# A change to a kernel

A Trainium2 kernel in Tile for eight cores. Each change is traced through the code before it is run; then its result is given, and at the end why.

## The inputs

From the reference program:

~~~python
kernel_name = 'mk_adj_resnorm_d4_adj_r2_aa1e63'
~~~

The reference program's inputs, by name, type and shape, before any split over the cores:

~~~text
x: bfloat16 [2048, 256]
adj: bfloat16 [2048, 2048]
L0_gnn_W: bfloat16 [8, 256, 32]
L0_gnn_b: bfloat16 [8, 32]
L1_gnn_W: bfloat16 [256, 1024]
L1_gnn_a: bfloat16 [4, 512, 1]
L2_gnn_W1: bfloat16 [512, 256]
L2_gnn_b1: bfloat16 [256]
L2_gnn_W2: bfloat16 [512, 256]
L2_gnn_b2: bfloat16 [256]
L3_gnn_W: bfloat16 [256, 256]
~~~

## The kernel

This version passes the check below.

~~~python
from contextlib import contextmanager
import concourse.bass as bass
from concourse import mybir
from concourse.libnrt import ArmIdentity
from concourse.masks import make_identity
from concourse.replica_groups import get_dma_mask_from_physical
BF = mybir.dt.bfloat16
F32 = mybir.dt.float32
ACTF = mybir.ActivationFunctionType
ALU = mybir.AluOpType
ENG = mybir.EngineType
CL = 20.0
LEAD = 2
DVE_TT = (15,)
WM = (15, 0, 4, 13)
def input_shard_spec():
    return {"adj": (("core_a", "core_b", "hbm"), None)}
def rank_address(arm, rank):
    logical = arm.logical - arm.logical % 8 + rank
    return next(ArmIdentity(k, n=128).pa for k in range(128) if ArmIdentity(k, n=128).logical == logical)
def kernel(tc, ins, outs):
    nc = tc.nc
    out = outs[0]
    groups = [list(range(8))]
    x, adj = ins["x"], ins["adj"]
    W0, b0 = ins["L0_gnn_W"], ins["L0_gnn_b"]
    W1, a1 = ins["L1_gnn_W"], ins["L1_gnn_a"]
    W2a, b2a, W2b, b2b = ins["L2_gnn_W1"], ins["L2_gnn_b1"], ins["L2_gnn_W2"], ins["L2_gnn_b2"]
    W3 = ins["L3_gnn_W"]
    with tc.sbuf_pool(name="sb", bufs=1) as sb, tc.sbuf_pool(name="wk", bufs=2) as wk, \
            tc.psum_pool(name="ps", bufs=1) as ps, \
            tc.manual_schedule(engines={ENG.PE, ENG.DVE, ENG.Activation, ENG.Pool}):
        def bank_a(shape, dt=F32):
            return ps.tile(shape, dt, name="pa", tag="a", bufs=4)
        def bank_t(shape, dt=BF):
            return ps.tile(shape, dt, name="pt", tag="t", bufs=2)
        def bank_y(shape=(128, 256)):
            return ps.tile(list(shape), F32, name="py", tag="y", bufs=2)
        a16 = sb.tile([16, 128], BF, name="a16")
        W1_sb = [sb.tile([128, 1024], BF, name=f"W1_sb{k}") for k in range(2)]
        adj_sb = [sb.tile([128, 2, 512], BF, name=f"adj_sb{g}") for g in range(4)]
        x_all = [sb.tile([128, 2, 2, 256], BF, name=f"x_all{g}") for g in range(4)]
        x_own = sb.tile([128, 2, 256], BF, name="x_own")
        W0_sb = [sb.tile([128, 8, 32], BF, name=f"W0_sb{k}") for k in range(2)]
        bias = sb.tile([128, 3, 256], BF, name="bias")
        nc.gpsimd.memset(bias[:], 0.0)
        W2a_sb = sb.tile([128, 4, 256], BF, name="W2a_sb")
        W2b_sb = sb.tile([128, 4, 256], BF, name="W2b_sb")
        W3_sb = sb.tile([128, 2, 256], BF, name="W3_sb")
        adjv = adj[:, :].rearrange("(p b) j -> p b j", b=2)
        xv = x[:, :].rearrange("(r p f) d -> p r f d", r=8, p=128)
        nc.sync.dma_start(out=a16[:], in_=a1[:, :, :].flatten().rearrange("(q d) -> q d", d=128))
        pid = nc.sync.partition_id()
        for g in range(4):
            nc.sync.dma_start(out=adj_sb[g][:], in_=adjv[:, :, g * 512:(g + 1) * 512])
        for g in range(4):
            if g == 2:
                for kc in range(2):
                    nc.sync.dma_start(out=W1_sb[kc][:], in_=W1[kc * 128:(kc + 1) * 128, :])
            if g == 3:
                for kc in range(2):
                    nc.sync.dma_start(out=W0_sb[kc][:], in_=W0[:, kc * 128:(kc + 1) * 128, :].rearrange("h k e -> k h e"))
            nc.sync.dma_start(out=x_all[g][:], in_=xv[:, 2 * g:2 * g + 2])
            if g == 0:
                for n, bsrc in enumerate((b0[:, :].flatten(), b2a[:], b2b[:])):
                    nc.sync.dma_start(out=bias[0:1, n], in_=bsrc.unsqueeze(0))
        nc.sync.dma_start(out=x_own[:], in_=x[bass.ds(pid * 256, 256), :].rearrange("(p f) d -> p f d", f=2))
        nc.scalar.preload_act_table_set("natural_log_exp_and_others")
        ident = sb.tile([128, 128], BF, name="ident")
        make_identity(nc, ident[:])
        junk = sb.tile([128, 512], BF, name="junk")
        nc.vector.memset(junk[:], 0.0)
        ones = sb.tile([128, 128], BF, name="ones")
        nc.vector.memset(ones[:], 1.0)
        eps = sb.tile([128, 1], F32, name="eps")
        nc.vector.memset(eps[:], 1e-5)
        nm256 = sb.tile([128, 128], BF, name="nm256")
        nc.vector.memset(nm256[:], -1.0 / 256)
        one1 = sb.tile([128, 1], F32, name="one1")
        nc.vector.memset(one1[:], 1.0)
        identp = sb.tile([128, 2, 256], BF, name="identp")
        nc.gpsimd.memset(identp[:], 0.0)
        for b in range(2):
            nc.gpsimd.tensor_copy(identp[:, b, b * 128:(b + 1) * 128], ident[:])
        X1 = [sb.tile([128, 142], F32, name=f"X1own{b}") for b in range(2)]
        X1b = [X1[b][:].bitcast(BF) for b in range(2)]
        x1 = [X1b[b][:, 0:256] for b in range(2)]
        E1f = [sb.tile([128, 8, 142], F32, name=f"E1_{b}") for b in range(2)]
        E1 = [E1f[b][:].bitcast(BF) for b in range(2)]
        XH = sb.tile([128, 3, 2, 131], F32, name="XH")
        XHb = XH[:].bitcast(BF)
        EH32 = [None] + [sb.tile([128, 8, 2, 131], F32, name=f"EH{h}") for h in range(1, 4)]
        EH = [None] + [EH32[h][:].bitcast(BF) for h in range(1, 4)]
        nc.gpsimd.memset(XHb[:, :, :, 256:258], 0.0)
        for b in range(2):
            nc.gpsimd.memset(X1[b][:], 0.0)
            nc.gpsimd.memset(X1b[b][:, 256:257], 4.0)
        e2_own = sb.tile([128, 2, 256], BF, name="e2_own")
        e3_own = sb.tile([128, 2, 256], BF, name="e3_own")
        e4_own = sb.tile([128, 2, 256], BF, name="e4_own")
        o_own = sb.tile([128, 2, 256], BF, name="o_own")
        E2 = [sb.tile([128, 8, 256], BF, name=f"E2_{b}") for b in range(2)]
        E3 = [sb.tile([128, 8, 256], BF, name=f"E3_{b}") for b in range(2)]
        E4 = [sb.tile([128, 8, 256], BF, name=f"E4_{b}") for b in range(2)]
        EO = [sb.tile([128, 8, 256], BF, name=f"EO_{b}") for b in range(2)]
        for b in range(2):
            nc.gpsimd.memset(EO[b][:], 0.0)
        adjT = sb.tile([128, 16, 2, 128], BF, name="adjT")
        eaT = [[sb.tile([128, 4, 256], BF, name=f"eaT{f}_{q}") for q in range(2)] for f in range(2)]
        def warm(n, width=256, early=False):
            pt = bank_y() if early else bank_t([128, 512], F32)
            for _ in range(n):
                nc.tensor.matmul(pt[:, 0:width], lhsT=junk[:, 0:128], rhs=junk[:, 0:width], start=True, stop=True)
        def agg_mm(accs, src, n, c, extra):
            for dc in range(2):
                nc.tensor.matmul(accs[dc][:], lhsT=src[:, dc * 128:(dc + 1) * 128],
                                 rhs=adjT[:, c].rearrange("p a i -> p (a i)"),
                                 start=(n == 0 and not extra), stop=(n == 15))
        def evac_agg(accs):
            res = wk.tile([128, 2, 256], BF, name="aggT0", bufs=1)
            nc.scalar.copy(res[:, 0], accs[0][:])
            nc.vector.tensor_copy(res[:, 1], accs[1][:])
            return res
        def agg_half(accs, E, f, b, first, rows=range(8)):
            for r in rows:
                for dc in range(2):
                    nc.tensor.matmul(accs[b][dc][:], lhsT=E[f][:, r, dc * 128:(dc + 1) * 128], rhs=adjT[:, 2 * r + f, b],
                                     start=(first and f == 0 and r == 0), stop=(f == 1 and r == 7))
        def stats(src):
            st = wk.tile([128, 6], F32, name="st", bufs=4)
            mv = wk.tile([128, 2], F32, name="mv", bufs=4)
            nc.vector.bn_stats(st[:], src)
            nc.vector.bn_aggr(mv[:], st[:])
            return mv
        def rsq(mv, scale=1.0, bias=None):
            rs = wk.tile([128, 1], F32, name="rs", bufs=4)
            nc.scalar.activation(rs[:], mv[:, 1:2], ACTF.Abs_reciprocal_sqrt, scale=scale, bias=eps[:] if bias is None else bias)
            return rs
        def ln_apply(dst, src, mv, rs):
            nc.vector.tensor_scalar(dst, src, mv[:, 0:1], rs[:], ALU.subtract, ALU.mult)
        def transpose_own(dst, src, b):
            pt = bank_t([128, 2, 128])
            for dc in range(2):
                nc.tensor.transpose(pt[:, dc], src[:, b, dc * 128:(dc + 1) * 128], ident[:])
            nc.vector.tensor_copy(dst[:, :, b * 128:(b + 1) * 128], pt[:])
        def adj_tr(g):
            pt = bank_t([128, 4, 2, 128])
            for c in range(4):
                r, f = (4 * g + c) // 2, c % 2
                for b in range(2):
                    nc.tensor.transpose(pt[:, c, b], adj_sb[g][:, b, (r % 2) * 256 + f:(r % 2) * 256 + 256:2], ident[:])
            nc.vector.tensor_copy(adjT[:, 4 * g:4 * g + 4], pt[:])
            for f in range(2):
                nc.scalar.activation(eaT[f][g // 2][:, 2 * (g % 2):2 * (g % 2) + 2],
                                     adjT[:, 4 * g + f:4 * g + 4:2].rearrange("p r a i -> p r (a i)"), ACTF.Exp)
        accs = [bank_a([128, 256]) for _ in range(2)]
        def agg0(g):
            for c in range(4 * g, 4 * g + 4):
                agg_mm(accs, x_all[g][:, (c // 2) % 2, c % 2], c, c, False)
        warm(12, early=True)
        for g in range(4):
            adj_tr(g)
            if g < 2:
                warm(2, early=True)
        aT = sb.tile([128, 16], BF, name="aT")
        bT = sb.tile([128, 2], F32, name="bT")
        pt = bank_t([128, 16])
        nc.tensor.transpose(pt[:], a16[:], ident[0:16, 0:16])
        nc.vector.tensor_copy(aT[:], pt[:])
        agg0(0)
        pt = bank_t([128, 2, 128])
        for dc in range(2):
            nc.tensor.transpose(pt[:, dc], bias[:, 0, dc * 128:(dc + 1) * 128], ident[:])
        nc.vector.tensor_copy(bT[:], pt[:, :, 0])
        agg0(1)
        W1T = sb.tile([128, 2, 8, 128], BF, name="W1T")
        for kc in range(2):
            pt = bank_t([128, 8, 128])
            for q in range(8):
                nc.tensor.transpose(pt[:, q], W1_sb[kc][:, q * 128:(q + 1) * 128], ident[:])
            (nc.vector.tensor_copy if kc else nc.scalar.copy)(W1T[:, kc], pt[:])
        pw = bank_a([128, 2, 4, 2])
        pm = bank_t([128, 8], F32)
        Wa = sb.tile([128, 2, 8], BF, name="Wa")
        Wac = sb.tile([128, 2, 8], BF, name="Wac")
        def wa_mm():
            for kc in range(2):
                for h in range(4):
                    for dc in range(2):
                        nc.tensor.matmul(pw[:, kc, h], lhsT=W1T[:, kc, 2 * h + dc],
                                         rhs=aT[:, 4 * h + dc:4 * h + 4:2], start=(dc == 0), stop=(dc == 1))
            nc.vector.tensor_copy(Wa[:].rearrange("p c (s h) -> p c s h", s=2), pw[:].rearrange("p c h s -> p c s h"))
        W0f = [W0_sb[kc][:].rearrange("p h e -> p (h e)") for kc in range(2)]
        W0T = sb.tile([128, 2, 2, 128], BF, name="W0T")
        Wz = sb.tile([128, 2, 8], BF, name="Wz")
        xbT = sb.tile([128, 2, 256], BF, name="xbT")
        agg0(2)
        wa_mm()
        pt = bank_t([128, 2, 2, 128])
        for kc in range(2):
            for dc in range(2):
                nc.tensor.transpose(pt[:, dc, kc], W0f[kc][:, dc * 128:(dc + 1) * 128], ident[:])
        nc.scalar.copy(W0T[:], pt[:])
        for kc in range(2):
            nc.tensor.matmul(pm[:], lhsT=nm256[:], rhs=Wa[:, kc], start=(kc == 0), stop=(kc == 1))
        for kc in range(2):
            nc.vector.tensor_tensor(Wac[:, kc], Wa[:, kc], pm[:], ALU.add)
        agg0(3)
        aggT = evac_agg(accs)
        pz = bank_a([128, 2, 8])
        for kc in range(2):
            for dc in range(2):
                nc.tensor.matmul(pz[:, kc], lhsT=W0T[:, dc, kc], rhs=Wac[:, dc], start=(dc == 0), stop=(dc == 1))
        ptx = bank_t([128, 2, 2, 128])
        for dc in range(2):
            for b in range(2):
                nc.tensor.transpose(ptx[:, dc, b], x_own[:, b, dc * 128:(dc + 1) * 128], ident[:])
        nc.vector.tensor_copy(Wz[:], pz[:])
        for dc in range(2):
            nc.scalar.activation(xbT[:, dc], ptx[:, dc].rearrange("p b i -> p (b i)"), ACTF.Identity, bias=bT[:, dc:dc + 1])
        ys = [bank_y() for _ in range(2)]
        for b in range(2):
            nc.tensor.matmul(ys[b][:], lhsT=ident[:], rhs=x_own[:, b], start=True, stop=False)
            nc.tensor.matmul(ys[b][:], lhsT=ones[:], rhs=bias[:, 0], start=False, stop=False)
            for kc in range(2):
                nc.tensor.matmul(ys[b][:], lhsT=aggT[:, kc, b * 128:(b + 1) * 128], rhs=W0f[kc], start=False, stop=(kc == 1))
        psd = bank_a([128, 2, 8])
        for b in range(2):
            rows = slice(b * 128, (b + 1) * 128)
            for kc in range(2):
                nc.tensor.matmul(psd[:, b], lhsT=aggT[:, kc, rows], rhs=Wz[:, kc], start=(kc == 0), stop=False)
            for dc in range(2):
                nc.tensor.matmul(psd[:, b], lhsT=xbT[:, dc, rows], rhs=Wac[:, dc], start=False, stop=(dc == 1))
        sdc = sb.tile([128, 2, 8], F32, name="sdc")
        sdr = [X1[b][:, 130:138] for b in range(2)]
        vp = [X1[b][:, 138:142] for b in range(2)]
        shl = sb.tile([128, 2, 2, 4], BF, name="shl")
        x1T = sb.tile([128, 2, 256], BF, name="x1T")
        r_bc = sb.tile([128, 4, 256], BF, name="r_bc")
        s_bc = sb.tile([128, 4, 256], F32, name="s_bc")
        dl = sb.tile([128, 2, 8], F32, name="dl")
        dl01 = sb.tile([128, 2, 8], F32, name="dl01")
        nmr = sb.tile([128, 1], F32, name="nmr")
        with tc.collective(replica_groups=groups, shared_outs=[t[:] for t in (*E1f, *EH32[1:])], sems=5) as cc:
            def send(k, dst, src):
                inc = cc.remote_dma_broadcast_einops(dst, src, remote_sem=cc.sems[k], repeat="R p f -> S p R f")
                cc.wait_inc(cc.sems[k], inc, acquire=[dst])
            stt = []
            for b in range(2):
                st = wk.tile([128, 6], F32, name="st", bufs=4)
                mv = wk.tile([128, 2], F32, name="mv", bufs=4)
                nc.vector.bn_stats(st[:], ys[b][:])
                nc.vector.bn_aggr(mv[:], st[:])
                stt.append([mv, wk.tile([128, 1], F32, name="lv", bufs=4), wk.tile([128, 1], F32, name="rs", bufs=4)])
            def rstd(b):
                mv, lv, rs = stt[b]
                nc.scalar.activation(lv[:], mv[:, 1:2], ACTF.Ln, bias=eps[:])
                nc.scalar.activation(rs[:], lv[:], ACTF.Exp, scale=-0.5)
            rstd(0)
            rstd(1)
            def x1_apply(b):
                mv, lv, rs = stt[b]
                if b == 0:
                    nc.vector.tensor_scalar(x1[0], ys[0][:], mv[:, 0:1], rs[:], ALU.subtract, ALU.mult)
                else:
                    nc.scalar.activation(x1[1], ys[1][:], ACTF.Identity, bias=nmr[:], scale=rs[:])
            for b in range(2):
                mv, lv, rs = stt[b]
                nc.vector.tensor_scalar(sdr[b], psd[:, b], rs[:], None, ALU.mult)
                if b == 1:
                    nc.vector.tensor_scalar(nmr[:], mv[:, 0:1], rs[:], -1.0, ALU.mult, ALU.mult)
                nc.vector.tensor_scalar(sdc[:, b], sdr[b], CL, -CL, ALU.min, ALU.max)
                nc.scalar.activation(X1[b][:, 129:130], sdc[:, b, 4:5], ACTF.Exp)
                nc.scalar.activation(vp[b], sdc[:, b, 4:8], ACTF.Exp, scale=0.01)
                x1_apply(b)
                send(b, E1f[b][:], X1[b][:])
            nc.vector.tensor_copy(shl[:, :, 0], sdc[:, :, 0:4])
            nc.vector.tensor_tensor(shl[:, :, 1], sdc[:, :, 0:4], shl[:, :, 0], ALU.subtract)
            warm(16)
            def s_rows(hp):
                pr = bank_y((128, 2, 256)) if hp else bank_a([128, 2, 256])
                for hh in range(2):
                    for b in range(2):
                        for lo in range(2):
                            nc.tensor.matmul(pr[:, hh, b * 128:(b + 1) * 128],
                                             lhsT=shl[:, b, lo, 2 * hp + hh:2 * hp + hh + 1].to_broadcast([128, 128]),
                                             rhs=ident[:], start=(lo == 0), stop=(lo == 1))
                nc.scalar.activation(r_bc[:, 2 * hp:2 * hp + 2], pr[:], ACTF.Exp, scale=0.99)
                return pr
            def head_rows(h):
                for b in range(2):
                    ph = bank_y() if h > 1 else bank_a([128, 256])
                    for dc in range(2):
                        nc.tensor.matmul(ph[:], lhsT=x1T[:, dc, b * 128:(b + 1) * 128],
                                         rhs=W1_sb[dc][:, h * 256:(h + 1) * 256], start=(dc == 0), stop=(dc == 1))
                    nc.scalar.activation(XHb[:, h - 1, b, 0:256], ph[:], ACTF.Copy, scale=vp[b][:, h:h + 1])
                send(1 + h, EH32[h][:].rearrange("p r f c -> p r (f c)"), XH[:, h - 1].rearrange("p f c -> p (f c)"))
            pr = s_rows(0)
            for b in range(2):
                pt = bank_t([128, 2, 128])
                for dc in range(2):
                    nc.tensor.transpose(pt[:, dc], x1[b][:, dc * 128:(dc + 1) * 128], ident[:])
                nc.vector.tensor_copy(x1T[:, :, b * 128:(b + 1) * 128], pt[:])
            for b in range(2):
                nc.vector.tensor_copy(XH[:, :, b, 130:131], sdc[:, b, 5:8].unsqueeze(2))
                nc.vector.tensor_scalar(XHb[:, :, b, 256:257], vp[b][:, 1:4].unsqueeze(2), 4.0, None, ALU.mult)
                nc.scalar.activation(XH[:, :, b, 129:130], sdc[:, b, 5:8].unsqueeze(2), ACTF.Exp, scale=0.99)
            head_rows(1)
            y1 = []
            y1p = sb.tile([128, 2, 256], F32, name="y1p")
            def y1_init():
                for b in range(2):
                    y1.append(bank_y())
                    nc.tensor.matmul(y1[b][:], lhsT=ident[:], rhs=x1[b], start=True, stop=False)
            Ps, pos, atts = {}, {}, {}
            def produce(t):
                h, g = t // 4, t % 4
                f, r0 = g // 2, (4 * g) % 8
                if t in (0, 2):
                    nc.vector.tensor_scalar(dl[:, f], E1f[f][:, :, 134], CL, -CL, ALU.min, ALU.max)
                    nc.vector.tensor_scalar(dl01[:, f], dl[:, f], 0.01, None, ALU.mult)
                P = Ps[t] = wk.tile([128, 4, 256], BF, name="P", bufs=8)
                for k in (1, 2, 3, 0):
                    r = r0 + k
                    if k == 1:
                        tmp = wk.tile([128, 256], F32, name="tmp", bufs=4)
                        if h == 0:
                            nc.scalar.activation(tmp[:], pr[:, 0] if t < 2 else s_bc[:, h], ACTF.Relu, bias=dl[:, f, r:r + 1])
                            nc.scalar.activation(P[:, k], tmp[:], ACTF.Exp, scale=0.99, bias=dl01[:, f, r:r + 1])
                        else:
                            nc.scalar.activation(tmp[:], s_bc[:, h], ACTF.Relu, bias=EH32[h][:, r, f, 130:131])
                            nc.scalar.activation(P[:, k], tmp[:], ACTF.Exp, scale=0.99)
                    elif h == 0:
                        (nc.gpsimd if (t, k) == (0, 0) else nc.vector).tensor_scalar(P[:, k], r_bc[:, h], E1f[f][:, r, 129:130], E1f[f][:, r, 138:139], ALU.mult, ALU.max)
                    else:
                        nc.vector.tensor_scalar(P[:, k], r_bc[:, h], EH32[h][:, r, f, 129:130], 1.0, ALU.mult, ALU.max)
                    if k == 3:
                        nc.vector.tensor_tensor(P[:, 2:4], P[:, 2:4], eaT[f][r0 // 4][:, 2:4], ALU.mult)
                eng = nc.vector if t in DVE_TT else nc.gpsimd
                eng.tensor_tensor(P[:, 0:2], P[:, 0:2], eaT[f][r0 // 4][:, 0:2], ALU.mult)
            def mm_units(units):
                for b in range(2):
                    for t, k in units:
                        att_mm(t, k, b)
            def att_mm(t, k, b):
                h, g = t // 4, t % 4
                f, r0 = g // 2, (4 * g) % 8
                if h not in pos:
                    pos[h] = [bank_a([128, 257]) for _ in range(2)]
                nc.tensor.matmul(pos[h][b][:], lhsT=Ps[t][:, k, b * 128:(b + 1) * 128],
                                 rhs=E1[f][:, r0 + k, 0:257] if h == 0 else EH[h][:, r0 + k, f, 0:257],
                                 start=(g == 0 and k == 2), stop=(g == 3 and k == 1))
            def recip(h, b):
                rz = wk.tile([128, 1], F32, name="rz", bufs=4)
                nc.vector.reciprocal(rz[:], pos[h][b][:, 256:257])
                return rz
            def epilogue(h):
                att = atts[h] = wk.tile([128, 2, 256], BF, name="att")
                for b in range(2):
                    rz = recip(h, b)
                    nc.scalar.activation(att[:, b], pos[h][b][:, 0:256], ACTF.Copy, scale=rz[:])
            def tail_tr():
                att = atts[0]
                attT = atts["T"] = wk.tile([128, 2, 2, 128], BF, name="attT", bufs=1)
                pt = bank_t([128, 2, 2, 128])
                for b in range(2):
                    for dc in range(2):
                        nc.tensor.transpose(pt[:, b, dc], att[:, b, dc * 128:(dc + 1) * 128], ident[:])
                nc.scalar.copy(attT[:], pt[:])
            def tail_mm(h):
                for b in range(2):
                    if h == 0:
                        for dc in range(2):
                            nc.tensor.matmul(y1[b][:], lhsT=atts["T"][:, b, dc], rhs=W1_sb[dc][:, 0:256], start=False, stop=False)
                    else:
                        nc.tensor.matmul(y1[b][:], lhsT=ident[:], rhs=atts[h][:, b], start=False, stop=(h == 2))
            for t in range(16 + LEAD):
                if t == 2:
                    nc.scalar.copy(s_bc[:, 0:2], pr[:])
                    head_rows(2)
                if t == 4:
                    pr1 = s_rows(1)
                    nc.scalar.copy(s_bc[:, 2:4], pr1[:])
                if t == 6:
                    head_rows(3)
                if t < 16:
                    produce(t)
                if t == 5:
                    for wt, src in ((W2a_sb, W2a), (W2b_sb, W2b), (W3_sb, W3)):
                        nc.gpsimd.memset(wt[:, 0, 0:2], 0.0)
                        nc.sync.dma_start(out=wt[:], in_=src[:, :].rearrange("(c k) n -> k c n", k=128))
                if t == 15:
                    nc.scalar.preload_act_table_set("abs_reciprocal_sqrt_and_small")
                c = t - LEAD
                if c >= 0:
                    if c == 15:
                        tail_mm(2)
                        mm_units([(15, 2), (15, 3), (14, 0), (14, 1), (15, 0), (15, 1)])
                    else:
                        mm_units([(c, 2), (c, 3)])
                        if c > 0:
                            mm_units([(c - 1, 0), (c - 1, 1)])
                    if c in (4, 8, 13):
                        epilogue(c // 4 - 1)
                    if c == 7:
                        tail_tr()
                    if c == 9:
                        y1_init()
                        tail_mm(0)
                    if c == 11:
                        tail_mm(1)
        y1f = sb.tile([128, 2, 256], F32, name="y1f")
        mvs, rss = [None] * 2, [None] * 2
        for b in range(2):
            nc.scalar.copy(y1p[:, b], y1[b][:])
        def last_head(b):
            rz = recip(3, b)
            nc.vector.scalar_tensor_tensor(y1f[:, b], pos[3][b][:, 0:256], rz[:], y1p[:, b], ALU.mult, ALU.add)
        def nbias(mv, rs):
            nb = wk.tile([128, 1], F32, name="nb", bufs=4)
            nc.vector.tensor_scalar(nb[:], mv[:, 0:1], rs[:], -1.0, ALU.mult, ALU.mult)
            return nb
        def own_T(dst, src, b):
            pt = bank_t([128, 2, 128])
            for dc in range(2):
                nc.tensor.transpose(pt[:, dc], src[:, b, dc * 128:(dc + 1) * 128], ident[:])
            nc.scalar.copy(dst[:, :, b * 128:(b + 1) * 128], pt[:])
        @contextmanager
        def exchange(Es, own):
            with tc.collective(replica_groups=groups, shared_outs=[o[:] for o in Es], sems=len(Es)) as cc:
                def send(b):
                    inc = cc.remote_dma_broadcast_einops(Es[b][:], own[:, b], remote_sem=cc.sems[b], repeat="R p f -> S p R f")
                    cc.wait_inc(cc.sems[b], inc, acquire=[Es[b][:]])
                yield send
        x2T = sb.tile([128, 2, 256], BF, name="x2T")
        hT = sb.tile([128, 2, 256], BF, name="hT")
        xh = sb.tile([128, 2, 256], F32, name="xh")
        y3 = sb.tile([128, 2, 256], F32, name="y3")
        x3s = sb.tile([128, 2, 256], F32, name="x3s")
        y4 = sb.tile([128, 2, 256], F32, name="y4")
        with exchange(E2, e2_own) as send:
            warm(WM[0])
            dg = bank_t([128, 2], F32)
            for b in range(2):
                for c in range(16):
                    nc.tensor.matmul(dg[:, b:b + 1], lhsT=adjT[:, c, b], rhs=ones[:, 0:1], start=(c == 0), stop=(c == 15))
            last_head(0)
            mvs[0] = stats(y1f[:, 0])
            rss[0] = rsq(mvs[0])
            ln_apply(e2_own[:, 0], y1f[:, 0], mvs[0], rss[0])
            send(0)
            last_head(1)
            mvs[1] = stats(y1f[:, 1])
            rss[1] = rsq(mvs[1])
            ln_apply(e2_own[:, 1], y1f[:, 1], mvs[1], rss[1])
            send(1)
        deg1 = sb.tile([128, 2], F32, name="deg1")
        epsd = sb.tile([128, 2], F32, name="epsd")
        sqd = sb.tile([128, 2], F32, name="sqd")
        nc.vector.tensor_scalar(deg1[:], dg[:], 1.0, None, ALU.add)
        nc.vector.tensor_scalar(epsd[:], deg1[:], 1e-5, None, ALU.mult)
        nc.scalar.activation(sqd[:], deg1[:], ACTF.Abs_reciprocal_sqrt)
        nc.vector.tensor_tensor(sqd[:], sqd[:], deg1[:], ALU.mult)
        def conv(E, own, ownT, W, nb, warms, after, act_evac=False, after2=None):
            accs = [[bank_a([128, 128]) for _ in range(2)] for _ in range(2)]
            ys = [bank_y() for _ in range(2)]
            own_T(ownT, own, 0)
            warm(warms)
            def fin(b):
                res = wk.tile([128, 2, 128], BF, name="aggT")
                nc.scalar.copy(res[:, 0], accs[b][0][:])
                (nc.scalar.copy if act_evac and b else nc.vector.tensor_copy)(res[:, 1], accs[b][1][:])
                for dc in range(2):
                    nc.tensor.matmul(ys[b][:], lhsT=res[:, dc], rhs=W[:, 2 + dc], start=False, stop=(dc == 1))
            agg_half(accs, E, 0, 0, True)
            own_T(ownT, own, 1)
            for b in range(2):
                nc.tensor.matmul(ys[b][:], lhsT=ones[:], rhs=bias[:, nb], start=True, stop=False)
                for dc in range(2):
                    nc.tensor.matmul(ys[b][:], lhsT=ownT[:, dc, b * 128:(b + 1) * 128], rhs=W[:, dc], start=False, stop=False)
            agg_half(accs, E, 0, 1, True)
            agg_half(accs, E, 1, 0, True)
            agg_half(accs, E, 1, 1, True, range(4))
            fin(0)
            after(0, ys[0])
            agg_half(accs, E, 1, 1, True, range(4, 8))
            fin(1)
            if after2:
                after2(0)
            after(1, ys[1])
            if after2:
                after2(1)
        with exchange(E3, e3_own) as send:
            def after(b, y):
                if b == 0:
                    nc.scalar.activation(e3_own[:, b], y[:], ACTF.Relu)
                else:
                    nc.vector.tensor_scalar(e3_own[:, b], y[:], 0.0, None, ALU.max)
                send(b)
            conv(E2, e2_own, x2T, W2a_sb, 1, WM[1], after)
        for b in range(2):
            nc.vector.tensor_tensor(xh[:, b], e3_own[:, b], e2_own[:, b], ALU.add)
        with exchange(E4, e4_own) as send:
            def after(b, y):
                nc.vector.scalar_tensor_tensor(y3[:, b], y[:], 0.0, xh[:, b], ALU.max, ALU.add)
                mvs[b] = stats(y3[:, b])
            def after2(b):
                ln_apply(e4_own[:, b], y3[:, b], mvs[b], rsq(mvs[b], scale=deg1[:, b:b + 1], bias=epsd[:, b:b + 1]))
                send(b)
            conv(E3, e3_own, hT, W2b_sb, 2, WM[2], after, True, after2)
        for b in range(2):
            rx = wk.tile([128, 1], F32, name="rx")
            nc.vector.tensor_tensor(rx[:], rsq(mvs[b])[:], sqd[:, b:b + 1], ALU.mult)
            ln_apply(x3s[:, b], y3[:, b], mvs[b], rx)
        accs = [[bank_a([128, 128]) for _ in range(2)] for _ in range(2)]
        def own4(b):
            for dc in range(2):
                nc.tensor.matmul(accs[b][dc][:], lhsT=e4_own[:, b, dc * 128:(dc + 1) * 128], rhs=ident[:], start=True, stop=False)
        warm(WM[3])
        own4(0)
        ov = out[:, :].rearrange("(r p f) d -> p r f d", r=8, p=128)
        pieces = [(0, 0, 64), (0, 64, 128), (1, 0, 64), (1, 64, 128)]
        with tc.collective(replica_groups=groups, shared_outs=[o[:] for o in EO], sems=4) as cc:
            def to_root(b):
                for arm in tc.SwitchCoreId([ENG.Pool, ENG.SP], n=128):
                    r, root = arm.logical % 8, rank_address(arm, 0)
                    if r == 0 and b == 0:
                        cc.wait_entry_barrier(synchronizes=[EO[b][:]])
                    for k, (bb, lo, hi) in enumerate(pieces):
                        if bb != b:
                            continue
                        if r:
                            cc.remote_dma(EO[b][lo:hi, r], o_own[lo:hi, b], remote_sem=cc.sems[k], pid=root.pnc, routing_id=root.rid,
                                          dma_engine_mask=get_dma_mask_from_physical(arm.pa.phys, root.phys))
                        else:
                            inc = sum(get_dma_mask_from_physical(rank_address(arm, q).phys, root.phys).bit_count() for q in range(1, 8))
                            cc.wait_inc(cc.sems[k], inc, acquire=[EO[b][lo:hi]])
                            if lo == 0:
                                nc.sync.dma_start(out=ov[:, 0, b], in_=o_own[:, b])
                            nc.sync.dma_start(out=ov[lo:hi, 1:8, b], in_=EO[b][lo:hi, 1:8])
            def fin4(b):
                res = wk.tile([128, 2, 128], BF, name="aggT")
                nc.scalar.copy(res[:, 0], accs[b][0][:])
                (nc.scalar.copy if b else nc.vector.tensor_copy)(res[:, 1], accs[b][1][:])
                y = bank_y()
                for dc in range(2):
                    nc.tensor.matmul(y[:], lhsT=res[:, dc], rhs=W3_sb[:, dc], start=(dc == 0), stop=(dc == 1))
                return y
            def stat4(b, y):
                nc.vector.scalar_tensor_tensor(y4[:, b], y[:], 0.0, x3s[:, b], ALU.max, ALU.add)
                mvs[b] = stats(y4[:, b])
            def out4(b):
                ln_apply(o_own[:, b], y4[:, b], mvs[b], rsq(mvs[b], bias=epsd[:, b:b + 1]))
                to_root(b)
            agg_half(accs, E4, 0, 0, False)
            own4(1)
            agg_half(accs, E4, 0, 1, False)
            agg_half(accs, E4, 1, 0, False)
            agg_half(accs, E4, 1, 1, False, range(4))
            stat4(0, fin4(0))
            agg_half(accs, E4, 1, 1, False, range(4, 8))
            y = fin4(1)
            out4(0)
            stat4(1, y)
            out4(1)
~~~

## The check

Each version is built for the chip and then run in the instruction-level simulator with its race detector on. The run must end, and the outputs must be finite and agree with the reference within bounds. A version can fail by a data race, a semaphore race, a deadlock, NaN or inf, wrong values, a read of memory that it has not written, or a refusal by the build. The simulator fills memory that was never written with NaN and refuses most reads of bytes that still belong to an earlier tile. Tile gives a tile its slot at its first write; tiles of one tag take their slots in the order in which the code first writes them, while other ready work may be reordered; a deadlock over slots is found when the kernel is built.

## Change 1, to the kernel above

~~~diff
--- before.py
+++ after.py
@@ -6,6 +6,7 @@
 from concourse.replica_groups import get_dma_mask_from_physical
 BF = mybir.dt.bfloat16
 F32 = mybir.dt.float32
+I32 = mybir.dt.int32
 ACTF = mybir.ActivationFunctionType
 ALU = mybir.AluOpType
 ENG = mybir.EngineType
@@ -78,6 +79,8 @@
         nc.vector.memset(nm256[:], -1.0 / 256)
         one1 = sb.tile([128, 1], F32, name="one1")
         nc.vector.memset(one1[:], 1.0)
+        identf = sb.tile([128, 128], F32, name="identf")
+        nc.gpsimd.tensor_copy(identf[:], ident[:])
         identp = sb.tile([128, 2, 256], BF, name="identp")
         nc.gpsimd.memset(identp[:], 0.0)
         for b in range(2):
@@ -274,9 +277,13 @@
                 nc.scalar.activation(vp[b], sdc[:, b, 4:8], ACTF.Exp, scale=0.01)
                 x1_apply(b)
                 send(b, E1f[b][:], X1[b][:])
+            pe = bank_t([128, 256], F32)
             nc.vector.tensor_copy(shl[:, :, 0], sdc[:, :, 0:4])
             nc.vector.tensor_tensor(shl[:, :, 1], sdc[:, :, 0:4], shl[:, :, 0], ALU.subtract)
-            warm(16)
+            for n in range(16):
+                nc.tensor.matmul(pe[:], lhsT=ones[:], rhs=eaT[n % 2][n // 8][:, (n // 2) % 4], start=(n == 0), stop=(n == 15))
+            lnE = sb.tile([128, 256], F32, name="lnE")
+            nc.scalar.activation(lnE[:], pe[:], ACTF.Ln)
             def s_rows(hp):
                 pr = bank_y((128, 2, 256)) if hp else bank_a([128, 2, 256])
                 for hh in range(2):
@@ -313,6 +320,9 @@
                     y1.append(bank_y())
                     nc.tensor.matmul(y1[b][:], lhsT=ident[:], rhs=x1[b], start=True, stop=False)
             Ps, pos, atts = {}, {}, {}
+            big = sb.tile([128, 3], F32, name="big")
+            small = sb.tile([128, 3], BF, name="small")
+            flag = sb.tile([128, 1], I32, name="flag")
             def produce(t):
                 h, g = t // 4, t % 4
                 f, r0 = g // 2, (4 * g) % 8
@@ -389,6 +399,15 @@
                     for wt, src in ((W2a_sb, W2a), (W2b_sb, W2b), (W3_sb, W3)):
                         nc.gpsimd.memset(wt[:, 0, 0:2], 0.0)
                         nc.sync.dma_start(out=wt[:], in_=src[:, :].rearrange("(c k) n -> k c n", k=128))
+                if t == 16:
+                    for f in range(2):
+                        nc.vector.tensor_reduce(big[:, f:f + 1], E1f[f][:, :, 130:138], mybir.AxisListType.XY, ALU.max, apply_absolute_value=True)
+                    nc.vector.tensor_reduce(big[:, 2:3], lnE[:], mybir.AxisListType.X, ALU.max, apply_absolute_value=True)
+                    nc.vector.tensor_scalar(small[:], big[:], CL, None, ALU.is_le)
+                    pc = bank_t([128, 1], F32)
+                    for k in range(3):
+                        nc.tensor.matmul(pc[:], lhsT=ones[:], rhs=small[:, k:k + 1], start=(k == 0), stop=(k == 2))
+                    nc.vector.tensor_scalar(flag[:], pc[:], 384.0, None, ALU.is_lt)
                 if t == 15:
                     nc.scalar.preload_act_table_set("abs_reciprocal_sqrt_and_small")
                 c = t - LEAD
@@ -409,7 +428,47 @@
                         tail_mm(0)
                     if c == 11:
                         tail_mm(1)
+        unsafe = nc.values_load(flag[0:1, 0:1], engines=[ENG.PE, ENG.DVE, ENG.Activation], min_val=0, max_val=1)
+        fT = sb.tile([128, 16, 128], F32, name="fT")
+        fC = sb.tile([128, 16, 128], F32, name="fC")
+        fP = sb.tile([128, 16, 128], BF, name="fP")
+        fPT = sb.tile([128, 16, 128], BF, name="fPT")
+        fA = sb.tile([128, 256], BF, name="fA")
+        fAT = sb.tile([128, 2, 128], BF, name="fAT")
+        fm = sb.tile([128, 2], F32, name="fm")
+        def true_max(b):
+            nc.vector.tensor_copy(y1f[:, b], x1[b])
+            for h in range(4):
+                for n in range(16):
+                    r, f = n // 2, n % 2
+                    nc.tensor.matmul(fps[0][:, 0:128], lhsT=E1f[f][:, r, 134 + h:135 + h].to_broadcast([128, 128]), rhs=identf[:], start=True, stop=True)
+                    nc.vector.tensor_scalar(fT[:, n], fps[0][:, 0:128], sdr[b][:, h:h + 1], None, ALU.add)
+                    nc.vector.tensor_scalar(fC[:, n], fps[0][:, 0:128], CL, -CL, ALU.min, ALU.max)
+                    nc.vector.scalar_tensor_tensor(fT[:, n], fT[:, n], 0.01, fT[:, n], ALU.mult, ALU.max)
+                    nc.vector.tensor_tensor(fT[:, n], fT[:, n], adj_sb[r // 2][:, b, (r % 2) * 256 + f:(r % 2) * 256 + 256:2], ALU.add)
+                nc.vector.tensor_reduce(fm[:, 0:1], fT[:].rearrange("p n j -> p (n j)"), mybir.AxisListType.X, ALU.max)
+                nc.vector.tensor_scalar(fT[:], fT[:], fm[:, 0:1], None, ALU.subtract)
+                if h:
+                    nc.vector.scalar_tensor_tensor(fT[:], fC[:], -0.01, fT[:], ALU.mult, ALU.add)
+                nc.scalar.activation(fP[:], fT[:], ACTF.Exp)
+                for n in range(16):
+                    nc.tensor.transpose(fps[2][:, 0], fP[:, n], ident[:])
+                    nc.vector.tensor_copy(fPT[:, n], fps[2][:, 0])
+                    nc.tensor.matmul(fps[1][:, 0:257], lhsT=fPT[:, n], rhs=EH[h][:, n // 2, n % 2, 0:257] if h else E1[n % 2][:, n // 2, 0:257],
+                                     start=(n == 0), stop=(n == 15))
+                nc.vector.reciprocal(fm[:, 1:2], fps[1][:, 256:257])
+                if h:
+                    nc.vector.scalar_tensor_tensor(y1f[:, b], fps[1][:, 0:256], fm[:, 1:2], y1f[:, b], ALU.mult, ALU.add)
+                else:
+                    nc.vector.tensor_scalar(fA[:], fps[1][:, 0:256], fm[:, 1:2], None, ALU.mult)
+                    for dc in range(2):
+                        nc.tensor.transpose(fps[2][:, dc], fA[:, dc * 128:(dc + 1) * 128], ident[:])
+                    nc.vector.tensor_copy(fAT[:], fps[2][:])
+                    for dc in range(2):
+                        nc.tensor.matmul(fps[0][:], lhsT=fAT[:, dc], rhs=W1_sb[dc][:, 0:256], start=(dc == 0), stop=(dc == 1))
+                    nc.vector.tensor_tensor(y1f[:, b], fps[0][:], y1f[:, b], ALU.add)
         y1f = sb.tile([128, 2, 256], F32, name="y1f")
+        deg1 = sb.tile([128, 2], F32, name="deg1")
         mvs, rss = [None] * 2, [None] * 2
         for b in range(2):
             nc.scalar.copy(y1p[:, b], y1[b][:])
@@ -444,20 +503,24 @@
             for b in range(2):
                 for c in range(16):
                     nc.tensor.matmul(dg[:, b:b + 1], lhsT=adjT[:, c, b], rhs=ones[:, 0:1], start=(c == 0), stop=(c == 15))
+            nc.vector.tensor_scalar(deg1[:], dg[:], 1.0, None, ALU.add)
+            fps = [bank_y(), bank_y((128, 257)), bank_t([128, 2, 128])]
             last_head(0)
+            with tc.If(unsafe != 0):
+                true_max(0)
             mvs[0] = stats(y1f[:, 0])
             rss[0] = rsq(mvs[0])
             ln_apply(e2_own[:, 0], y1f[:, 0], mvs[0], rss[0])
             send(0)
             last_head(1)
+            with tc.If(unsafe != 0):
+                true_max(1)
             mvs[1] = stats(y1f[:, 1])
             rss[1] = rsq(mvs[1])
             ln_apply(e2_own[:, 1], y1f[:, 1], mvs[1], rss[1])
             send(1)
-        deg1 = sb.tile([128, 2], F32, name="deg1")
         epsd = sb.tile([128, 2], F32, name="epsd")
         sqd = sb.tile([128, 2], F32, name="sqd")
-        nc.vector.tensor_scalar(deg1[:], dg[:], 1.0, None, ALU.add)
         nc.vector.tensor_scalar(epsd[:], deg1[:], 1e-5, None, ALU.mult)
         nc.scalar.activation(sqd[:], deg1[:], ACTF.Abs_reciprocal_sqrt)
         nc.vector.tensor_tensor(sqd[:], sqd[:], deg1[:], ALU.mult)
~~~

### Trace

1. Hunks in order.
 - `I32` name.
 - `identf` [128,128] F32, a Pool copy of `ident`.
 - `warm(16)` becomes sixteen matmuls into `pe` (tag t) and an ACT `Ln` into `lnE` [128,256] F32.
 - `big`, `small`, `flag` are declared.
 - At `t == 16`: three reduces, a compare, three matmuls into `pc` (tag t), and `flag`.
 - After the loop: `values_load` on PE, DVE and Activation; seven scratch tiles; `true_max`; `deg1` declared earlier.
 - In the E2 exchange: `deg1` computed early, `fps` takes two y tiles and one t tile, and two `tc.If` blocks follow the `last_head` calls.

2. `identf`. `make_identity` writes `ident` before `nc.gpsimd.tensor_copy(identf[:], ident[:])`. Both sides are in SBUF, so Pool is a legal engine, and the dependency is tracked on the tile. This closes.

3. `pe`. For n=0 the rhs is `eaT[0][0][:, 0]`; for n=7 `eaT[1][0][:, 3]`; for n=15 `eaT[1][1][:, 3]`. Each is [128,256], and all 16 pairs (f, row) are visited once. `adj_tr` for g=0..3 wrote all four tiles: g//2 gives q, and 2*(g%2) gives rows 0:2 and 2:4. `start` is set at n=0 only, and `pe` has its bank to itself, 1024 of 2048 bytes. The sum over j of exp(adj) is positive, so `Ln` is finite. The `natural_log_exp_and_others` set, preloaded earlier, holds both exp and ln, as the Trainium skill's ScalarE page states.

4. Does `pe` block tag t? Two slots. Its predecessors are the W0 transpose tile (read by `nc.scalar.copy(W0T...)`) and `ptx` (read by the `xbT` activations). Both reads come earlier on ACT. The next t tiles are the x1 transposes, which need the slot of `ptx` and then that of `pe`; the reader of `pe` is the `lnE` activation, issued before `s_rows(0)`. No cycle is formed.

5. Reduces at `t == 16`. `E1f[f][:, :, 130:138]` is [128,8,8] F32; XY leaves [128,1]. The columns hold `sdr` from all cores. `produce` for t=0..3 already read E1f, so both sends have been acquired. `big` columns 0, 1 and 2 are all written before `small` reads them. Each `small` is 0 or 1, exact in bf16. `pc` sums 128 partitions times three columns, so 384 is the all-safe value, and `is_lt 384.0` gives 0 or 1 into I32. Output in SBUF, one PSUM input: legal for DVE.

6. Order around `pc`. DVE has finished issuing `produce(15)`, then the reduces, `small`, and a wait for `pc`. PE reaches the `pc` matmuls before the units of c=14, and has only units up to c=13 ahead, whose P tiles come from produces issued earlier on DVE, Activation and Pool. PE needs `small`, DVE needs `pc`: a straight chain, no loop. The slot comes from `tail_tr` or an x1 transpose, both read long before.

7. `values_load` reads `flag[0:1, 0:1]`, written once by DVE and never rewritten. The value exists on PE, DVE and Activation. Does any body instruction run on another engine? `true_max` uses `nc.tensor`, `nc.vector` and `nc.scalar` only, with no send and no DMA. So all three engines branch on one stored word, and Pool and SP have nothing inside. The builder's detailed treatment of an `If` within a collective is not printed; `SwitchCoreId` within one is in the kernel already.

8. Slots for `fps`. Tag y: the earlier tiles are `y1[0]`, `y1[1]`, whose last reads are the `nc.scalar.copy(y1p...)` calls, issued before. `fps[0]` and `fps[1]` take both; [128,257] F32 is 1028 bytes, one bank. Conv's `ys` are first written after the second `If`, the last user of `fps`. Tag t: warm, `dg`, `fps[2]`. `fps[2]` takes the slot of warm, which has only PE writers. Conv's `own_T` then needs the slot of `dg`: its one reader, `deg1`, now stands before both blocks. The following `own_T` or warm takes that of `fps[2]`, free after the second block. Tag a is not touched by the blocks, so `pos[3]` remains until `last_head(1)`.

9. Names. `fps`, `y1f` and `deg1` are assigned in `kernel` before any call of `true_max` or `rsq(... deg1 ...)`. The removed `deg1` computation is replaced ahead of `epsd`. If the blocks are skipped, `y1f` holds the value from `last_head`; the scratch tiles are read only where the same body wrote them.

10. Body operands. The first matmul: lhsT is a broadcast F32 column, rhs is `identf` F32, so the dtypes match; out[i,j] = d_j. n=0: r=0, f=0; n=9: r=4, f=1, adj slice `adj_sb[2][:, b, 1:256:2]`; n=15: r=7, f=1, slice 257:512:2. Each has 128 elements. `sdr[b][:, h]` adds s_i. Transposes write bf16 into `fps[2]`; DVE takes at most one PSUM input in every line; the accumulation into `fps[1]` is alone in its bank.

11. Arithmetic of the fallback. For h=0 the rhs carries 4.0 in column 256; for h>0 the rows are scaled by exp(0.01·clamped d), which `fC` times -0.01 removes. The max subtraction cancels in the quotient. `y1f` begins at `x1` and adds four heads, the same sum as `y1p` plus head 3. A taken branch would therefore also be right.

12. Activation sets. `Exp` in the body follows a preload of `abs_reciprocal_sqrt_and_small`. The ScalarE pages say that the back end puts a load before an activation that needs one and places loads per block, which covers the join before `rsq`.

13. Space, in bytes per partition. Inputs and weights 29440; constants 2816; X1, E1, XH, EH 38520; own and E2..EO 36864; adjT and eaT 16384; W1T, W0T, xbT, x1T, r_bc, s_bc, y1p, y1f 17408; x2T, hT, xh, y3, x3s, y4 10240; wk about 26432; small tiles about 700. This is about 178800. New: fT and fC 16384, fP and fPT 8192, fA and fAT 1024, identf 512, lnE 1024, in all 27136. Total about 205940 against about 212,800: roughly 6,900 bytes remain.

14. Weighing. No printed line leaves a wait unmet, an unwritten read or an illegal operand. The riskiest new access is the first write of `fps` inside a conditional block, closed by the y1p copies and by the early `deg1` read that frees the neighbouring slot. What remains is builder treatment of a block on three engines and the narrow space margin. The forecast is a pass.

Verdict before the run: it passes the check (chance of passing: 69 in 100).

### Result

The version passed the check.

## Why change 1 passed

A near version deadlocked:

~~~text
concourse.bass_interp.DeadlockException: Deadlock detected!
Tile pa_1055 (needed by I-954, BassTileConditionalBlock from kernel.py::513) is waiting for a slot of tag 'a' of pool 'ps' (bufs=4); only 1 of that tag's slots is held (by pa_805), but this control-flow block can't start until as many are free as its body uses.
If the tiles on a line above must be live at the same time, raise bufs= for their tag or give some of them another tag.
Core 0, ins I-1633, InstBNStats from kernel.py::135 deadlocked waiting for instruction I-1630, InstTensorScalarPtr from kernel.py::464 to complete in instruction I-1633
[cut]
~~~

From that version to this one (the hunks that bear on the fault; one other is left out):

~~~diff
--- before.py
+++ after.py
@@ -453,24 +452,20 @@
                     nc.vector.scalar_tensor_tensor(fT[:], fC[:], -0.01, fT[:], ALU.mult, ALU.add)
                 nc.scalar.activation(fP[:], fT[:], ACTF.Exp)
-                acc = bank_a([128, 257])
                 for n in range(16):
-                    pt = bank_t([128, 128])
-                    nc.tensor.transpose(pt[:], fP[:, n], ident[:])
-                    nc.vector.tensor_copy(fPT[:, n], pt[:])
-                    nc.tensor.matmul(acc[:], lhsT=fPT[:, n], rhs=EH[h][:, n // 2, n % 2, 0:257] if h else E1[n % 2][:, n // 2, 0:257],
+                    nc.tensor.transpose(fps[2][:, 0], fP[:, n], ident[:])
+                    nc.vector.tensor_copy(fPT[:, n], fps[2][:, 0])
+                    nc.tensor.matmul(fps[1][:, 0:257], lhsT=fPT[:, n], rhs=EH[h][:, n // 2, n % 2, 0:257] if h else E1[n % 2][:, n // 2, 0:257],
                                      start=(n == 0), stop=(n == 15))
-                nc.vector.reciprocal(fm[:, 1:2], acc[:, 256:257])
+                nc.vector.reciprocal(fm[:, 1:2], fps[1][:, 256:257])
                 if h:
-                    nc.vector.scalar_tensor_tensor(y1f[:, b], acc[:, 0:256], fm[:, 1:2], y1f[:, b], ALU.mult, ALU.add)
+                    nc.vector.scalar_tensor_tensor(y1f[:, b], fps[1][:, 0:256], fm[:, 1:2], y1f[:, b], ALU.mult, ALU.add)
                 else:
-                    nc.vector.tensor_scalar(fA[:], acc[:, 0:256], fm[:, 1:2], None, ALU.mult)
-                    pt = bank_t([128, 2, 128])
+                    nc.vector.tensor_scalar(fA[:], fps[1][:, 0:256], fm[:, 1:2], None, ALU.mult)
                     for dc in range(2):
-                        nc.tensor.transpose(pt[:, dc], fA[:, dc * 128:(dc + 1) * 128], ident[:])
-                    nc.vector.tensor_copy(fAT[:], pt[:])
-                    acc = bank_a([128, 256])
+                        nc.tensor.transpose(fps[2][:, dc], fA[:, dc * 128:(dc + 1) * 128], ident[:])
+                    nc.vector.tensor_copy(fAT[:], fps[2][:])
                     for dc in range(2):
-                        nc.tensor.matmul(acc[:], lhsT=fAT[:, dc], rhs=W1_sb[dc][:, 0:256], start=(dc == 0), stop=(dc == 1))
-                    nc.vector.tensor_tensor(y1f[:, b], acc[:], y1f[:, b], ALU.add)
+                        nc.tensor.matmul(fps[0][:], lhsT=fAT[:, dc], rhs=W1_sb[dc][:, 0:256], start=(dc == 0), stop=(dc == 1))
+                    nc.vector.tensor_tensor(y1f[:, b], fps[0][:], y1f[:, b], ALU.add)
         y1f = sb.tile([128, 2, 256], F32, name="y1f")
         deg1 = sb.tile([128, 2], F32, name="deg1")
@@ -510,4 +505,5 @@
                     nc.tensor.matmul(dg[:, b:b + 1], lhsT=adjT[:, c, b], rhs=ones[:, 0:1], start=(c == 0), stop=(c == 15))
             nc.vector.tensor_scalar(deg1[:], dg[:], 1.0, None, ALU.add)
+            fps = [bank_y(), bank_y((128, 257)), bank_t([128, 2, 128])]
             last_head(0)
             with tc.If(unsafe != 0):
~~~

The place most easily broken is PSUM slot use inside the `tc.If` blocks. `last_head(0)` has read `pos[3][0]`, but `pos[3][1]` is read only by `last_head(1)`, which stands after the first block, so one tag-a bank stays occupied across it.

In the near version `true_max` called `bank_a` itself: `acc = bank_a([128, 257])` for four heads plus `acc = bank_a([128, 256])` for h=0, five tiles a call in the printed lines, against `bufs=4`. The message gives the deciding rule: the block "can't start until as many are free as its body uses". It names tag 'a' and one held slot, pa_805; by the code that is `pos[3][1]`, the only tag-a tile with a read still to come. Three slots can be free, and the reader that would release the fourth comes after the block. The `InstBNStats` of `stats` then waits for the body's last `y1f` update.

This version takes no tag-a tile in the body. `fps = [bank_y(), bank_y((128, 257)), bank_t([128, 2, 128])]` names three tiles that all heads and both blocks reuse. Their slots are available: the `y1p` copies have read both y1 tiles, warm's t tile has no later reader, and the early `deg1` read releases `dg`, whose slot the next convolution needs. The deadlock is a build-time result; nothing printed shows whether the run took the branch, so its values are not shown to be right.

On a chip. No chip run of this version is shown, and a pass in the simulator leaves that open.

The trace in hindsight. The forecast was right. Step 8 decided it: "Tag a is not touched by the blocks, so `pos[3]` remains until `last_head(1)`", together with the slots of `fps`. The block-wide slot rule itself was not stated there; the near message supplies it.

Step 4 is false in "Its predecessors are the W0 transpose tile"; the two reads it names are on ACT, but it leaves out `pm`. By first write the tag-t order is the W0 transposes, `pm`, `ptx`, `pe`; the readers of `pm` are the two `Wac` `tensor_tensor` instructions on DVE. Those are issued earlier, so its conclusion stands.

The result settles step 14's doubts about the build accepting the three-engine block and about the space margin, which step 13's figures put at about 6,900 bytes.

To carry over. When a conditional block is put into a Tile kernel, compare per tag the slots that the PSUM tiles its body first writes will use with the slots free on entry (as the message puts it, the block waits "until as many are free as its body uses"), and look for a tile that is read only after the block.
